# A change to a kernel

A Trainium2 kernel in raw Bass for eight cores. Each change is traced through the code before it is run; then its result is given, and at the end why.

## The kernel

This version passes the check below. Parts that the changes do not touch are left out, as marked.

~~~python
from contextlib import ExitStack
import concourse.bass as bass
from concourse import mybir
P = 128
BANK = 512
F32 = mybir.dt.float32
F32R = mybir.dt.float32r
BF16 = mybir.dt.bfloat16
ALU = mybir.AluOpType
ACT = mybir.ActivationFunctionType
AX_X = mybir.AxisListType.X
CORES = 8
B, S, D = 8, 128, 256
KC = D // P
NH0, NKV0, HD0 = 16, 4, 128
GH = NH0 // NKV0
NE, TOPK, INTER = 32, 8, 96
# ... lines 18 to 20 left out
GW = EG * INTER
GT = GW // P
NH1 = 16
HD1 = D // NH1
HC = P // HD1
HB = 4
VW = HD1 + 1
LAST1 = D - HB * HD1
HIDDEN = 4 * D
HALF = HIDDEN // 2
QUARTER = HIDDEN // 4
POOLS = 208
QUADRANT = 32
HP = QUADRANT // HD1
HT = HIDDEN // P
RND = 12582912.0
LN_EPS, RMS_EPS = 1e-5, 1e-6
WGU = 2 * KC * GW
WDN = GT * D
WM = WGU + WDN
LEAD = 4
# ... lines 42 to 48 stand in the diff
    (0, D), (D, D), (2 * D, HIDDEN), (2 * D + HIDDEN, HIDDEN), (2 * D + 2 * HIDDEN, D)))
ROWS = 3 * D + 2 * HIDDEN
K_MADE, K_SQ, K_SUMS, K_NORM, K_SCALED, K_TURNED, K_KEPT = range(1, 8)
SIGNALS = """
x_in ctx_in cols_in mask_in bk_in wk_in wv_in gate_in wkv1_in wqp_in bias1_in wf_in0 wf_in1 wf_in2 out_stored
ident ones bk_zeroed head_mask powers key_scale
# ... lines 55 to 59 left out
k1_made k1_kept v1_made v1_kept v1_ready pair_mask keys1
wqp_scale wqp_ready wqp_turned wqp_kept wp_split units_zeroed
wsum gamma_made gamma_ready wf_raw wf_clipped wf_ready
x3_scale x3_ready x3_turned x3_kept q1_made q1_kept0 q1_kept1 s1 s1_max s1_exp p1_turned p1_kept0 p1_kept1
pv1 o1_made o1_by_127 o_ready o_turned o1_kept out1 x2_biased x3_added
# ... lines 65 to 68 left out
def build(nc, io, out):
    with ExitStack() as ctx:
        room = ctx
        def sb(name, shape, dt=F32):
            return room.enter_context(nc.sbuf_tensor(name, shape, dt))
        psum = ctx.enter_context(nc.psum_tensor("psum", [P, 8 * BANK], F32))
        bank = [psum[:, i * BANK:(i + 1) * BANK] for i in range(8)]
# ... lines 76 to 81 left out
        cols = sb("cols", [P, COLS])
        mask = sb("mask", [P, S])
        gate_t = sb("gate_t", [P, KC, NE])
        wkv1 = sb("wkv1", [P, KC, 2 * D])
        wqp = sb("wqp", [P, 2 * KC, D])
# ... lines 87 to 89 left out
        ident = sb("ident", [P, P])
        ones = sb("ones", [P, P])
# ... lines 92 to 99 left out
        w_scale = sb("w_scale", [P, 2 * KC])
# ... lines 101 to 143 left out
        share = sb("share", [P, TOPK])
        cum = sb("cum", [P, TOPK])
        kept = sb("kept", [P, TOPK])
        left = sb("left", [P, TOPK])
# ... lines 148 to 154 stand in the diff
        amax = sb("amax", [P, 4])
        scale = sb("scale", [P, 4])
        inv = sb("inv", [P, 4])
        low = sb("low", [P, 4])
        whole = sb("whole", [P, D])
        centred = sb("centred", [P, D])
        nmax1 = sb("nmax1", [P, NH1])
        rinv1 = sb("rinv1", [P, NH1])
# ... lines 163 to 169 left out
        v1b = sb("v1b", [P, NH1, VW])
# ... lines 171 to 185 left out
        wdl = sb("wdl", [P, WDN], F32R)
        wgh = sb("wgh", [P, 2, WGU], F32R)
        wgl = sb("wgl", [P, 2, WGU], F32R)
        hh = sb("hh", [P, 2, GW], F32R)
# ... lines 190 to 197 stand in the diff
        wp_hi = sb("wp_hi", [P, KC, D], F32R)
        wp_lo = sb("wp_lo", [P, KC, D], F32R)
        o1_127 = sb("o1_127", [P, D])
        attention1.close()
        room = ctx
        units = sb("units", [P, 3 * QUADRANT])
        units_t = sb("units_t", [3 * QUADRANT, P], F32R)
        gate_b = sb("gate_b", [3 * QUADRANT, HIDDEN], F32R)
# ... lines 206 to 209 left out
        hid_rnd = sb("hid_rnd", [P, HIDDEN])
        hid_t = sb("hid_t", [P, HT, S], BF16)
        y = sb("y", [P, D])
        SA, SB, TURN, QA, QB, PT, OT, ACC = 0, 7, 2, 4, 5, 6, 3, 1
# ... lines 214 to 226 stand in the diff
                engine.wait_ge(s["h_split"], SPLIT_DOWN.index(g) + 1)
            else:
                engine.wait_ge(s["h_kept"], WHOLE_DOWN.index(g) + 1)
        def turned_bank(g):
            return bank[0] if g >= LEAD and g % 2 == 0 else bank[TURN]
        def down_place(g):
            if g < LEAD:
                return wdh[:, :], wdl[:, :]
            i, half = divmod(g - LEAD, 2)
            at = slice(half * WDN, (half + 1) * WDN)
            return wgh[:, i, at], wgl[:, i, at]
        by_head = lambda a, n: a.rearrange("p (h e) -> p h e", h=n)
        spread = lambda a, n: a.rearrange("p (h o) -> p h o", o=1).broadcast_to([P, a.shape[1], n])
        heads = lambda g: slice(g * GH, (g + 1) * GH)
        @block.sync
        def _(sp):
            sp.dma_start(x[:, :], io["x"]).then_inc(s["x_in"], 16)
            sp.dma_start(wkv0[:, 0], io["wk0"]).then_inc(s["wk_in"], 16)
            for g in range(NKV0):
                sp.dma_start(wq[:, g], io["wq"][g]).then_inc(wq_in[g], 16)
                if g == 0:
                    sp.dma_start(cols[:, :], io["cols"]).then_inc(s["cols_in"], 16)
# ... lines 249 to 253 left out
            sp.dma_start(wkv1[:, :, :], io["wkv1"]).then_inc(s["wkv1_in"], 16)
            sp.dma_start(gate_t[:, :, :], io["gate_t"]).then_inc(s["gate_in"], 16)
            sp.dma_start(wqp[:, :, :], io["wqp"]).then_inc(s["wqp_in"], 16)
# ... lines 257 to 266 left out
        def _(pe):
            def turn(to, src, n, signal):
                for c in range(n):
                    last = nc.tensor.transpose(to[:, c * P:(c + 1) * P], src[:, c * P:(c + 1) * P], ident[:, :])
                last.then_inc(s[signal], 1)
            def keep_clock(n, to):
                for _ in range(n):
                    nc.tensor.matmul(to[:, 0:P], ones[:, :], ones[:, :], start=True, stop=True)
            pe.wait_ge(s["ones"], 1)
            keep_clock(WARM_START, bank[QA])
            pe.wait_ge(s["ident"], 2)
# ... lines 278 to 346 left out
            def keys1():
# ... lines 348 to 387 left out
            def weight_sizes(first, end):
                pe.wait_ge(s["wsum"], end)
                nc.tensor.matmul(bank[SB][:, first:end], ones[:, :], wsum[:, first:end], start=True, stop=True).then_inc(s["gamma_made"], 1)
# ... lines 391 to 410 left out
            def gate_up(g):
# ... lines 412 to 415 left out
                if g == 1:
                    pe.wait_ge(s["v1_kept"], 1)
                    pe.wait_ge(s["wqp_kept"], 2)
                if g == 2:
                    pe.wait_ge(s["gamma_ready"], 1)
                if g >= 3:
                    pe.wait_ge(s["weighed"], g - 2)
                if g >= LEAD:
                    pe.wait_ge(s["x_lo"], 1)
                    for half in range(2):
                        pe.wait_ge(s["wgu_lo"], 2 * (g - LEAD) + half + 1)
                        for c in range(KC):
                            at = slice((half * KC + c) * GW, (half * KC + c + 1) * GW)
                            high, low = wgh[:, g % 2, at], wgl[:, g % 2, at]
                            to = gu_bank[g % 3][half][:, 0:GW]
# ... lines 431 to 435 left out
                for half in range(2):
                    for c in range(KC):
                        at = (half * KC + c) * GW
                        last = nc.tensor.matmul(gu_bank[g % 3][half][:, 0:GW], xn_t[:, 1, c, :], wm[:, g, at:at + GW],
                                                start=c == 0, stop=c == KC - 1)
                last.then_inc(s["gate_up"], 1)
            def turn_hidden(g):
# ... lines 443 to 452 left out
                turn(turned_bank(g), h0[:, g % 3], GT, "h_turned")
            def down(g):
                wait_kept(pe, g)
                to = bank[ACC][:, 0:D]
                if g not in SPLIT_DOWN:
                    for t in range(GT):
                        at = WGU + t * D
                        last = nc.tensor.matmul(to, h0_t[:, g % 2, t * P:(t + 1) * P], wm[:, g, at:at + D],
                                                start=False, stop=g == NG - 1 and t == GT - 1)
                else:
                    pe.wait_ge(s["wdn_lo"], SPLIT_DOWN.index(g) + 1)
                    place = down_place(g)
                    for t in range(GT):
                        high, low = (w[:, t * D:(t + 1) * D] for w in place)
                        h_high, h_low = (h[:, g % 2, t * P:(t + 1) * P] for h in (hh, hl))
                        nc.tensor.matmul(to, h_high, high, start=False, stop=False)
                        nc.tensor.matmul(to, h_high, low, start=False, stop=False)
                        last = nc.tensor.matmul(to, h_low, high, start=False, stop=g == NG - 1 and t == GT - 1)
# ... lines 471 to 478 left out
                down(g)
            for g in range(NG - AHEAD, NG):
                if g + 1 < NG:
                    turn_hidden(g + 1)
# ... lines 483 to 540 stand in the diff
            pe.wait_ge(s["wp_split"], 2)
            for part in (wp_hi, wp_lo):
                for c in range(KC):
                    last = nc.tensor.matmul(bank[0][:, 0:D], o1_t[:, c, :], part[:, c, :], start=part is wp_hi and c == 0,
                                            stop=part is wp_lo and c == KC - 1)
            last.then_inc(s["out1"], 1)
            keep_clock(WARM_NORM, bank[5])
            pe.wait_ge(s["x4_ready"], 1)
            turn(bank[TURN], whole, KC, "x4_turned")
            pe.wait_ge(s["x4_kept"], 1)
            pe.wait_ge(s["wf_ready"], 2)
            for half in range(2):
                at = slice(half * HALF, (half + 1) * HALF)
                for c in range(KC):
                    last = nc.tensor.matmul(s1_bank[2 + half], x4_t[:, c, :], w_ffn[:, 1, c * HIDDEN:][:, at],
                                            start=c == 0, stop=c == KC - 1)
                    if half == 0 and c == 0:
                        pe.wait_ge(s["x4_ready"], 2)
                        nc.tensor.transpose(bank[TURN][0:3 * QUADRANT, 0:P], units[:, :], ident[:, :]).then_inc(s["x4_turned"], 1)
                last.then_inc(s["mm_val"], 1)
                for c in range(KC):
                    nc.tensor.matmul(s1_bank[half], x4_t[:, c, :], w_ffn[:, 0, c * HIDDEN:][:, at], start=c == 0, stop=False)
# ... lines 563 to 565 left out
                nc.tensor.matmul(s1_bank[half], units_t[:, :], gate_b[:, at], start=False, stop=True).then_inc(s["mm_gate"], 1)
            keep_clock(WARM_HIDDEN, bank[TURN])
            for quarter, signal, n in ((0, "h_ready0", 1), (3, "h_ready1", 1), (1, "h_ready0", 2), (2, "h_ready0", 2)):
                pe.wait_ge(s[signal], n)
                turn(bank[H_BANK[quarter]], hid_rnd[:, quarter * QUARTER:(quarter + 1) * QUARTER], QUARTER // P, "hid_turned")
            pe.wait_ge(s["wf_ready"], 3)
            for i, (quarter, signal, n) in enumerate(((0, "hid_kept1", 1), (3, "hid_kept0", 1), (1, "hid_kept1", 2), (2, "hid_kept0", 2))):
                pe.wait_ge(s[signal], n)
                for r in range(HT // 4):
                    c = quarter * HT // 4 + r
                    last = nc.tensor.matmul(bank[ACC][:, 0:D], hid_t[:, c, :], w_ffn[:, 2, c * D:(c + 1) * D],
# ... lines 577 to 579 left out
        def _(dve):
            steps = [0]
            def chained(ins):
                steps[0] += 1
                ins.then_inc(s["chain"], 1)
                dve.wait_ge(s["chain"], steps[0])
            def moments(n, src):
# ... lines 587 to 589 left out
            def variance(n):
                i = n - 1
                nc.vector.tensor_scalar(vpe[:, i:i + 1], mv[:, i, 1:2], LN_EPS, None, ALU.add).then_inc(s[f"vpe{n}"], 1)
# ... lines 593 to 596 left out
            def normed_and_quantised(n, src, i, floor):
                a = amax[:, i:i + 1]
                moments(n, src)
                nc.vector.tensor_scalar(low[:, i:i + 1], mv[:, n - 1, 1:2], LN_EPS, floor ** 2, ALU.add, ALU.mult).then_inc(s[f"vpe{n}"], 1)
                ins = nc.vector.tensor_scalar(centred[:, :], src, mv[:, n - 1, 0:1], None, ALU.subtract)
                variance(n)
                chained(ins)
                chained(nc.vector.tensor_reduce(a, centred[:, :], AX_X, ALU.max, apply_absolute_value=True))
                dve.wait_ge(s[f"rstd{n}"], 1)
                chained(nc.vector.tensor_scalar(a, a, 1.0 / 127.0, low[:, i:i + 1], ALU.mult, ALU.max))
                inverse = nc.vector.reciprocal(inv[:, i:i + 1], a)
                if n == 3:
                    dve.wait_ge(s["rstd3"], 2)
                    nc.vector.tensor_scalar(scale[:, i:i + 1], a, rstd[:, n - 1:n], None, ALU.mult).then_inc(s["x3_scale"], 1)
                chained(inverse)
                return nc.vector.tensor_scalar(whole[:, :], centred[:, :], inv[:, i:i + 1], RND, ALU.mult, ALU.add)
            nc.vector.memset(ones[:, :], 1.0).then_inc(s["ones"], 1)
# ... lines 614 to 618 left out
            dve.wait_ge(s["cols_in"], 16)
# ... lines 620 to 622 left out
            nc.vector.tensor_reduce(pair_mask[:, :], head_mask[:, :].rearrange("p (i j) -> p j i", j=HP), AX_X, ALU.add
                                    ).then_inc(s["pair_mask"], 1)
            def key_sums():
                dve.wait_ge(s["keys0"], K_SQ)
                chained(nc.vector.tensor_reduce(k_sum[:, 0, :], by_head(k_sq[:, :], NKV0), AX_X, ALU.add))
                nc.vector.tensor_scalar(k_sum[:, 1, :], k_sum[:, 0, :], HD0 * RMS_EPS, None, ALU.add).then_inc(s["keys0"], 1)
            def scale_keys():
                dve.wait_ge(s["keys0"], K_NORM)
                nc.vector.tensor_tensor(by_head(k_scaled[:, :], NKV0), by_head(bank[SA], NKV0), spread(k_norm[:, :], HD0),
                                        ALU.mult).then_inc(s["keys0"], 1)
            def keep_queries(g):
                dve.wait_ge(s["q_made"], g + 1)
                nc.vector.tensor_tensor(by_head(q_t[:, g, :], GH), by_head(q_bank[g % 2], GH),
                                        spread(cols[:, g * GH:(g + 1) * GH], S), ALU.add).then_inc(s["q_kept"], 1)
            def query_sums(g):
                dve.wait_ge(s["ssq"], g + 1)
                nc.vector.tensor_scalar(q_eps[:, heads(g)], bank[TURN][:, D + g * GH:D + (g + 1) * GH], HD0 * RMS_EPS, None,
                                        ALU.add).then_inc(s["q_eps"], 1)
            def masked_scores(g):
# ... lines 642 to 647 left out
                for r in range(GH):
                    h = g * GH + r
                    last = nc.vector.scalar_tensor_tensor(sc[:, g % 2, r * S:(r + 1) * S], s_bank[g % 2][:, r * S:(r + 1) * S],
                                                          q_norm[:, h:h + 1], mask[:, :], ALU.mult, ALU.add)
                last.then_inc(s["scores_read"], 1)
            def largest_scores(g):
                dve.wait_ge(s["scores_read"], g + 1)
                nc.vector.tensor_reduce(nmax[:, heads(g)], by_head(sc[:, g % 2], GH), AX_X, ALU.max, negate=True
# ... lines 656 to 659 left out
            def scales_of_wqp():
                dve.wait_ge(s["wqp_in"], 16)
                for j in range(2):
                    last = nc.vector.tensor_reduce(w_amax[:, j * KC:(j + 1) * KC], wqp[:, j * KC:(j + 1) * KC, :], AX_X, ALU.max,
                                                   apply_absolute_value=True)
                chained(last)
                chained(nc.vector.tensor_scalar(w_scale[:, :], w_amax[:, :], 1.0 / 127.0, 1e-8, ALU.mult, ALU.max))
                nc.vector.reciprocal(w_inv[:, :], w_scale[:, :]).then_inc(s["wqp_scale"], 1)
            def dequantised_wqp():
                dve.wait_ge(s["wqp_scale"], 1)
# ... lines 670 to 676 stand in the diff
                dve.wait_ge(s["pv"], g + 1)
                if g >= 2:
                    dve.wait_ge(s["y0"], g - 1)
                nc.vector.tensor_scalar(o_t[:, g % 2], bank[OT], cols[:, BV0][:, g:g + 1], None, ALU.add).then_inc(s["o_kept"], 1)
# ... lines 681 to 708 left out
            nc.vector.tensor_tensor(x1[:, :], x[:, :], bank[ACC][:, 0:D], ALU.add).then_inc(s["x1_added"], 1)
# ... lines 710 to 712 left out
            nc.vector.tensor_scalar(xn[:, :], x1[:, :], mv[:, 1, 0:1], None, ALU.subtract).then_inc(s["xn2"], 1)
            nc.vector.tensor_scalar(vpe[:, 1:2], mv[:, 1, 1:2], LN_EPS, None, ALU.add).then_inc(s["vpe2"], 1)
            def gammas(n, at):
                dve.wait_ge(s["gamma_made"], n)
                chained(nc.vector.tensor_scalar(gamma[:, at], bank[SB][:, at], 1.0 / (D * HIDDEN), 1e-5, ALU.mult, ALU.max))
                nc.vector.reciprocal(ginv[:, at], gamma[:, at]).then_inc(s["gamma_ready"], 1)
            def low_x():
                dve.wait_ge(s["x_hi"], 1)
                nc.vector.tensor_tensor(xl[:, :, :], xn_t[:, 1], xh[:, :, :].bitcast(F32), ALU.subtract).then_inc(s["x_lo"], 1)
            gammas(1, slice(0, 2))
# ... lines 723 to 726 left out
            nc.vector.tensor_tensor(r_max[:, :], r_max[:, :], rstd[:, 1:2], ALU.mult).then_inc(s["r_max"], 1)
# ... lines 728 to 748 left out
            def weighed_gate_times_up(g):
# ... lines 750 to 752 left out
                for e in range(EG):
                    at = slice(e * INTER, (e + 1) * INTER)
# ... lines 755 to 757 left out
            def clipped_wf(j):
                dve.wait_ge(s["wf_raw"], j + 1)
                nc.vector.tensor_scalar(wf[:, j, :], wf[:, j, :], RND + 1.0, RND - 1.0, ALU.min, ALU.max).then_inc(s["wf_clipped"], 1)
            def ternary_wf(j):
                dve.wait_ge(s["wf_clipped"], j + 1)
                nc.vector.tensor_scalar(w_ffn[:, j, :], wf[:, j, :], RND, None, ALU.subtract).then_inc(s["wf_ready"], 1)
            def low_gate_up(g, half):
                dve.wait_ge(s["wgu_hi"], 2 * (g - LEAD) + half + 1)
                at = slice(half * WGU // 2, (half + 1) * WGU // 2)
                nc.vector.tensor_tensor(wgl[:, g % 2, at], wm[:, g, at], wgh[:, g % 2, at].bitcast(F32), ALU.subtract
                                        ).then_inc(s["wgu_lo"], 1)
            def low_down(g):
                dve.wait_ge(s["wdn_hi"], SPLIT_DOWN.index(g) + 1)
                high, low = down_place(g)
                nc.vector.tensor_tensor(low, wm[:, g, WGU:], high.bitcast(F32), ALU.subtract).then_inc(s["wdn_lo"], 1)
            def low_hidden(g):
                dve.wait_ge(s["h_hi"], SPLIT_DOWN.index(g) + 1)
                nc.vector.tensor_tensor(hl[:, g % 2, :], turned_bank(g)[:, 0:GW], hh[:, g % 2, :].bitcast(F32), ALU.subtract
# ... lines 776 to 802 left out
            weighed_gate_times_up(7)
            low_down(6)
            low_hidden(6)
            clipped_wf(1)
# ... lines 807 to 825 stand in the diff
                nc.vector.tensor_tensor(by_head(o1[:, h * HD1:(h + n) * HD1], n), part[:, :, 0:HD1], spread(rinv1[:, h:h + n], HD1),
                                        ALU.mult).then_inc(s["o1_made"], 1)
            largest1(0)
            largest1(1)
            largest1(2)
            keep_probs1(0)
            largest1(3)
            keep_probs1(1)
            ternary_wf(1)
# ... lines 835 to 841 stand in the diff
            weighted_values(NH1 - HB, HB, bank[LATE])
            dve.wait_ge(s["o1_made"], 2)
            chained(nc.vector.tensor_reduce(amax[:, 1:2], o1[:, LAST1:], AX_X, ALU.max, apply_absolute_value=True))
            chained(nc.vector.reciprocal(inv[:, 1:2], amax[:, 1:2]))
            dve.wait_ge(s["o1_by_127"], 2)
            nc.vector.tensor_scalar(whole[:, :], o1_127[:, :], inv[:, 1:2], RND, ALU.mult, ALU.add).then_inc(s["o_ready"], 1)
            scaled = nc.vector.tensor_scalar(scale[:, 1:2], amax[:, 1:2], 1.0 / 127.0, None, ALU.mult)
# ... lines 849 to 851 left out
            nc.vector.scalar_tensor_tensor(x3[:, :], bank[0][:, 0:D], scale[:, 1:2], x2b[:, :], ALU.mult, ALU.add
                                           ).then_inc(s["x3_added"], 1)
            dve.wait_ge(s["x3_added"], 1)
            normed_and_quantised(4, x3[:, :], 2, 1e-5 / 127.0).then_inc(s["x4_ready"], 1)
            dve.wait_ge(s["rstd4"], 2)
            for j in range(2):
                last = nc.vector.scalar_tensor_tensor(unit[:, j:j + 1], amax[:, 2:3], rstd[:, 3:4], gamma[:, j:j + 1], ALU.mult, ALU.mult)
# ... lines 859 to 862 left out
            for row in range(2):
                nc.vector.tensor_copy(units[:, row * QUADRANT:row * QUADRANT + 1], unit_hi[:, :].bitcast(F32))
            nc.vector.tensor_tensor(units[:, 2 * QUADRANT:2 * QUADRANT + 1], inv_unit[:, :], unit_hi[:, :].bitcast(F32), ALU.subtract
                                    ).then_inc(s["x4_ready"], 1)
            chained(nc.vector.memset(hid[:, HIDDEN + 1:], 1e-5))
            halves = [slice(half * HALF, (half + 1) * HALF) for half in range(2)]
            for half in range(2):
                dve.wait_ge(s["mm_val"], half + 1)
                nc.vector.scalar_tensor_tensor(val[:, halves[half]], bank[6 + half], unit[:, 1:2], bias1[:, BVAL][:, halves[half]],
                                               ALU.mult, ALU.add).then_inc(s["val_biased"], 1)
            def hidden(half):
                dve.wait_ge(s["gate_silu"], half + 1)
                dve.wait_ge(s["val_biased"], half + 1)
                at = slice(half * HALF + POOLS, (half + 1) * HALF)
                nc.vector.tensor_tensor(hid[:, at], gate_s[:, at], val[:, at], ALU.mult).then_inc(s["hid_dve"], 1)
            largest = lambda to, src: nc.vector.tensor_reduce(to, src, AX_X, ALU.max, apply_absolute_value=True)
# ... lines 879 to 881 left out
            first = largest(hid[:, HIDDEN:HIDDEN + 1], hid[:, 0:HALF])
            hidden(1)
            chained(first)
# ... lines 885 to 890 left out
            for at in (slice(0, QUARTER), slice(QUARTER, 3 * QUARTER)):
                nc.vector.tensor_scalar(hid_rnd[:, at], hid_127[:, at], inv[:, 3:4], RND, ALU.mult, ALU.add).then_inc(s["h_ready0"], 1)
            nc.vector.tensor_scalar(unit[:, 2:3], amax[:, 3:4], gamma[:, 2:3], 1.0 / 127.0, ALU.mult, ALU.mult)
            for i, quarter in ((1, 3), (3, 2)):
                dve.wait_ge(s["hid_turned"], i + 1)
                nc.vector.tensor_scalar(turned_place(quarter), turned_quarter(quarter), RND, None, ALU.subtract).then_inc(s["hid_kept0"], 1)
            dve.wait_ge(s["ffn_out"], 1)
            dve.wait_ge(s["x3_biased"], 1)
            nc.vector.scalar_tensor_tensor(y[:, :], bank[ACC][:, 0:D], unit[:, 2:3], x3b[:, :], ALU.mult, ALU.add).then_inc(s["done"], 1)
        @block.scalar
        def _(act):
# ... lines 902 to 904 left out
            act.wait_ge(s["ones"], 1)
            nc.scalar.activation(seen[:, 0:1], ones[:, 0:1], ACT.Exp)
            def keep_x(n):
                act.wait_ge(s[f"x{n}_turned"], 1)
                nc.scalar.activation(xn_t[:, n - 1], by_head(bank[TURN][:, 0:D], KC), ACT.Copy).then_inc(s[f"x{n}_kept"], 1)
            def keep_keys():
                act.wait_ge(s["keys0"], K_TURNED)
                act.wait_ge(s["key_scale"], 1)
                nc.scalar.activation(k_t[:, :], bank[PT], ACT.Copy, scale=key_scale[:, 0:1]).then_inc(s["keys0"], 1)
# ... lines 914 to 918 left out
            def exps(g):
# ... lines 920 to 922 left out
                for r in range(GH):
                    h = g * GH + r
                    last = nc.scalar.activation(prob[:, g % 2, r * S:(r + 1) * S], sc[:, g % 2, r * S:(r + 1) * S], ACT.Exp,
                                                bias=nmax[:, h:h + 1], accum_out=rsum[:, h:h + 1])
                last.then_inc(s["exps"], 1)
            def keep_probs(g):
# ... lines 929 to 931 left out
                nc.scalar.activation(p_t[:, g % 2], bank[PT], ACT.Copy).then_inc(s["p_kept"], 1)
            def keep_out(g):
# ... lines 934 to 936 left out
                nc.scalar.activation(o_t[:, g % 2], bank[OT], ACT.Identity, bias=cols[:, BV0][:, g:g + 1]).then_inc(s["o_kept"], 1)
            keep_x(1)
            act.wait_ge(s["keys0"], K_MADE)
            nc.scalar.activation(k_sq[:, :], bank[SA], ACT.Square).then_inc(s["keys0"], 1)
# ... lines 941 to 944 left out
            act.wait_ge(s["cols_in"], 16)
# ... lines 946 to 949 left out
            nc.scalar.activation(v[:, :], bank[ACC], ACT.Copy).then_inc(s["v_kept"], 1)
# ... lines 951 to 957 left out
            def sizes(j):
                act.wait_ge(s[f"wf_in{j}"], 16)
                act.wait_ge(s["q_made"], NKV0)
                if j == 2:
                    act.wait_ge(s["down"], 1)
                    own, src = wm[:, 0, 0:KC * HIDDEN], wf[:, j, :]
                else:
                    own, src = wq[:, j * KC:(j + 1) * KC], wf[:, j, :].rearrange("p (g c n) -> p g c n", g=KC, c=KC)
                nc.scalar.activation(own, src, ACT.Abs, accum_out=wsum[:, j:j + 1]).then_inc(s["wsum"], 1)
            act.wait_ge(s["k1_made"], 1)
            for c in range(KC):
                last = nc.scalar.activation(k1_t[:, c, :], bank[QA][:, c * S:(c + 1) * S], ACT.Identity, bias=cols[:, BK1][:, c:c + 1])
# ... lines 970 to 972 left out
            act.wait_ge(s["v1_made"], 1)
            nc.scalar.activation(v1[:, :], bank[QB][:, 0:D], ACT.Copy).then_inc(s["v1_kept"], 1)
            keep_x(2)
            act.wait_ge(s["x2_kept"], 1)
# ... lines 977 to 983 stand in the diff
            def silus(g):
                act.wait_ge(s["gate_up"], g + 1)
                if g >= 2:
                    act.wait_ge(s["weighed"], g - 1)
                nc.scalar.activation(silu[:, g % 2, :], gu_bank[g % 3][0][:, 0:GW], ACT.Silu, scale=rstd[:, 1:2]).then_inc(s["silu"], 1)
            def keep_hidden(g):
# ... lines 990 to 992 left out
                if g not in SPLIT_DOWN:
                    nc.scalar.activation(h0_t[:, g % 2, :], turned_bank(g)[:, 0:GW], ACT.Copy).then_inc(s["h_kept"], 1)
                else:
                    nc.scalar.activation(hh[:, g % 2, :], turned_bank(g)[:, 0:GW], ACT.Copy).then_inc(s["h_hi"], 1)
            def high_gate_up(g, half):
# ... lines 998 to 1000 left out
                at = slice(half * WGU // 2, (half + 1) * WGU // 2)
                nc.scalar.activation(wgh[:, g % 2, at], wm[:, g, at], ACT.Copy).then_inc(s["wgu_hi"], 1)
            def high_down(g):
# ... lines 1004 to 1008 left out
                nc.scalar.activation(down_place(g)[0], wm[:, g, WGU:], ACT.Copy).then_inc(s["wdn_hi"], 1)
            def raw_wf(j):
                act.wait_ge(s["gamma_ready"], 2 if j == 2 else 1)
                nc.scalar.activation(wf[:, j, :], wf[:, j, :], ACT.Copy, bias=RND, scale=ginv[:, j:j + 1]).then_inc(s["wf_raw"], 1)
# ... lines 1013 to 1038 left out
            silus(7)
            keep_hidden(5)
            high_down(6)
            keep_hidden(6)
            sizes(2)
# ... lines 1044 to 1065 stand in the diff
                act.wait_ge(s["o1_made"], n)
                nc.scalar.activation(o1_127[:, at], o1[:, at], ACT.Copy, scale=127.0).then_inc(s["o1_by_127"], 1)
            act.wait_ge(s["o_turned"], 1)
            nc.scalar.activation(o1_t[:, :, :], by_head(bank[TURN][:, 0:D], KC), ACT.Copy, bias=-RND).then_inc(s["o1_kept"], 1)
            nc.scalar.activation(seen[:, 1:2], ident[:, 0:1], ACT.Silu)
            act.wait_ge(s["wf_clipped"], 3)
            nc.scalar.activation(w_ffn[:, 2, :], wf[:, 2, :], ACT.Copy, bias=-RND).then_inc(s["wf_ready"], 1)
            act.wait_ge(s["x4_turned"], 1)
            nc.scalar.activation(x4_t[:, :, :], by_head(bank[TURN][:, 0:D], KC), ACT.Copy, bias=-RND).then_inc(s["x4_kept"], 1)
            act.wait_ge(s["x4_turned"], 2)
            nc.scalar.activation(units_t[:, :], bank[TURN][0:3 * QUADRANT, 0:P], ACT.Copy).then_inc(s["x4_kept"], 1)
            for half in range(2):
                act.wait_ge(s["mm_gate"], half + 1)
                nc.scalar.activation(gate_s[:, half * HALF:(half + 1) * HALF], s1_bank[half], ACT.Silu, scale=unit[:, 0:1]
                                     ).then_inc(s["gate_silu"], 1)
            for half in range(2):
                at = slice(half * HALF, (half + 1) * HALF)
                act.wait_ge(s["hid_dve"], half + 1)
                act.wait_ge(s["hid_pool"], half + 1)
                nc.scalar.activation(hid_127[:, at], hid[:, at], ACT.Copy, scale=127.0).then_inc(s["hid_by_127"], 1)
            act.wait_ge(s["h_inv"], 1)
            act.wait_ge(s["hid_by_127"], 2)
            nc.scalar.activation(hid_rnd[:, 3 * QUARTER:], hid_127[:, 3 * QUARTER:], ACT.Copy, bias=RND, scale=inv[:, 3:4]
                                 ).then_inc(s["h_ready1"], 1)
            for i, quarter in ((0, 0), (2, 1)):
                act.wait_ge(s["hid_turned"], i + 1)
                nc.scalar.activation(turned_place(quarter), turned_quarter(quarter), ACT.Copy, bias=-RND).then_inc(s["hid_kept1"], 1)
        @block.gpsimd
        def _(pool):
            nc.gpsimd.memset(ident[:, :], 0.0).then_inc(s["ident"], 1)
            nc.gpsimd.memset(pos_half[:, :], 0.5).then_inc(s["powers"], 1)
            nc.gpsimd.memset(neg_half[:, :], -0.5).then_inc(s["powers"], 1)
            pool.wait_ge(s["ident"], 1)
            nc.gpsimd.affine_select(out=ident[:, :], in_=ident[:, :], compare_op=ALU.not_equal, fill=1.0,
                                    base=0, pattern=[[-1, P]], channel_multiplier=1).then_inc(s["ident"], 1)
# ... lines 1101 to 1106 left out
            nc.gpsimd.memset(head_mask[:, :], float(HD1) ** -0.5).then_inc(s["head_mask"], 1)
            pool.wait_ge(s["head_mask"], 1)
            nc.gpsimd.affine_select(out=head_mask[:, :], in_=head_mask[:, :], compare_op=ALU.is_ge, fill=0.0,
                                    base=0, pattern=[[-HD1, HC]], channel_multiplier=1).then_inc(s["head_mask"], 1)
            pool.wait_ge(s["head_mask"], 2)
            nc.gpsimd.affine_select(out=head_mask[:, :], in_=head_mask[:, :], compare_op=ALU.is_ge, fill=0.0,
                                    base=HD1 - 1, pattern=[[HD1, HC]], channel_multiplier=-1).then_inc(s["head_mask"], 1)
# ... lines 1114 to 1116 left out
            def normed_probs(g):
# ... lines 1118 to 1120 left out
                nc.gpsimd.tensor_tensor(by_head(probn[:, g % 2], GH), by_head(prob[:, g % 2], GH), spread(rinv[:, heads(g)], S),
                                        ALU.mult).then_inc(s["probs"], 1)
# ... lines 1123 to 1127 left out
            normed_probs(0)
            query_norms(3)
            normed_probs(1)
            normed_probs(2)
            normed_probs(3)
# ... lines 1133 to 1138 stand in the diff
                spread_keys(c)
            inverse_std(2)
            pool.wait_ge(s["gate_up"], 1)
            nc.gpsimd.memset(v1b[:, :, HD1:VW], 1.0)
            pool.wait_ge(s["weighed"], NG)
# ... lines 1144 to 1146 left out
            nc.gpsimd.tensor_tensor(v1b[:, :, 0:HD1], by_head(v1[:, :], NH1), by_head(bias1[:, BV1], NH1), ALU.add).then_inc(s["v1_ready"], 1)
            def floor_and_inverse_std(n, i):
                pool.wait_ge(s[f"vpe{n}"], 1)
                nc.gpsimd.tensor_tensor(low[:, i:i + 1], low[:, i:i + 1], pos_half[:, :], ALU.pow).then_inc(s[f"rstd{n}"], 1)
                inverse_std(n, 2)
# ... lines 1152 to 1158 stand in the diff
            nc.gpsimd.tensor_tensor(low_row, bias1[QUADRANT:QUADRANT + 1, BG], low_row.bitcast(F32), ALU.subtract
                                    ).then_inc(s["gate_b_split"], 1)
            pool.wait_ge(s["gate_b_split"], 2)
            floor_and_inverse_std(4, 2)
            pool.wait_ge(s["x4_ready"], 2)
            nc.gpsimd.tensor_tensor(x3b[:, :], x3[:, :], bias1[:, BO], ALU.add).then_inc(s["x3_biased"], 1)
            for half in range(2):
                pool.wait_ge(s["gate_silu"], half + 1)
                pool.wait_ge(s["val_biased"], half + 1)
                at = slice(half * HALF, half * HALF + POOLS)
                nc.gpsimd.tensor_tensor(hid[:, at], gate_s[:, at], val[:, at], ALU.mult).then_inc(s["hid_pool"], 1)
def lay_out(i):
    import numpy as np
    a = {n: np.asarray(w) for n, w in i.items()}
# ... lines 1173 to 1185 stand in the diff
    shared = {
# ... lines 1187 to 1194 stand in the diff
    }
    shared = {f"in_{n}": np.ascontiguousarray(w) for n, w in shared.items()}
    return [{**shared, "in_x": np.ascontiguousarray(a["x"][b]), "in_ctx_t": np.ascontiguousarray(chunked(a["ctx_2048"][b].T))}
            for b in range(CORES)]
def kernel(**inputs):
    import numpy as np
# ... lines 1201 to 1208 left out
    return np.stack([r.results[b]["out"] for b in range(CORES)])
~~~

## The check

Each version is built for the chip and then run in the instruction-level simulator with its race detector on. The run must end, and the outputs must be finite and agree with the reference within bounds. A version can fail by a data race, a semaphore race, a deadlock, NaN or inf, wrong values, a read of memory that it has not written, or a refusal by the build. The simulator fills memory that was never written with NaN and refuses most reads of bytes that still belong to an earlier tile.

## Change 1, to the kernel above

~~~diff
--- before.py
+++ after.py
@@ -42,7 +42,7 @@
 AHEAD = 3
 SPLIT_DOWN = (1, 3, 4, 5, 6)
 WHOLE_DOWN = tuple(g for g in range(NG) if g not in SPLIT_DOWN)
-WARM_START, WARM_KEYS, WARM_QUERY, WARM_MAXIMA, WARM_NORM, WARM_PROBS, WARM_LAST, WARM_OUT, WARM_HIDDEN = 11, 1, 12, 6, 15, 2, 1, 6, 15
+WARM_START, WARM_KEYS, WARM_QUERY, WARM_MAXIMA, WARM_NORM, WARM_PROBS, WARM_OUT, WARM_HIDDEN = 11, 1, 9, 1, 15, 2, 6, 15
 BQ0, BV0, QN, KN, BQ1, BK1 = (slice(a, a + n) for a, n in ((0, NH0), (16, NKV0), (20, 1), (21, 1), (22, KC), (24, KC)))
 COLS = 26
 BV1, BP, BG, BVAL, BO = (slice(a, a + n) for a, n in (
@@ -148,7 +148,9 @@
         find = sb("find", [P, TOPK])
         comb = sb("comb", [P, NE])
         kd = sb("kd", [P, KC, HP, S])
-        wqp_t = sb("wqp_t", [P, 2, KC, D])
+        wq_whole = sb("wq_whole", [P, KC, D], BF16)
+        wp_t = sb("wp_t", [P, KC, D])
+        q1_bias = sb("q1_bias", [P, KC, S])
         gamma = sb("gamma", [P, 3])
         ginv = sb("ginv", [P, 3])
         w_ffn = sb("w_ffn", [P, 3, KC * HIDDEN], BF16)
@@ -190,8 +192,9 @@
         hl = sb("hl", [P, 2, GW], F32R)
         split.close()
         room = attention1
-        x_dq = sb("x_dq", [P, D])
-        x3_t = sb("x3_t", [P, KC, S])
+        diag = sb("diag", [P, S])
+        token_scale = sb("token_scale", [P, S])
+        x3_t = sb("x3_t", [P, KC, S], BF16)
         q1_t = sb("q1_t", [P, KC, S])
         prob1 = sb("prob1", [P, NH1, S])
         p1_t = sb("p1_t", [P, 4, HB * S])
@@ -214,13 +217,14 @@
         q_bank = (bank[QA], bank[QB])
         s_bank = (bank[SA], bank[SB])
         gu_bank = ((bank[3], bank[4]), (bank[5], bank[6]), (bank[7], bank[0]))
-        p1_bank = (bank[0], bank[3])
+        score_bank = ((bank[4], bank[5], bank[6], bank[7]), (bank[0], bank[1], bank[2], bank[3]))
+        p1_bank = (bank[4], bank[5], bank[6], bank[7])
         q1_bank = (bank[3], bank[0])
         s1_bank = (bank[4], bank[5], bank[6], bank[7])
         H_BANK = (0, 4, 5, 3)
         turned_quarter = lambda i: by_head(bank[H_BANK[i]][:, 0:QUARTER], QUARTER // P)
         turned_place = lambda i: hid_t[:, i * HT // 4:(i + 1) * HT // 4, :]
-        LATE = 6
+        EARLY, LATE = 4, 5
         block = ctx.enter_context(nc.Block())
         def wait_kept(engine, g):
             if g in SPLIT_DOWN:
@@ -483,58 +487,62 @@
                 down(g)
                 if g == NG - 2:
                     weight_sizes(2, 3)
-            keep_clock(WARM_QUERY, bank[5])
+            quadrant = lambda j: slice(j * QUADRANT, (j + 1) * QUADRANT)
+            place = lambda j, c: score_bank[c][j][:, 0:HP * S]
+            def biased_scores1(c):
+                for j in range(4):
+                    nc.tensor.matmul(place(j, c), q1_bias[quadrant(j), c, :], kd[quadrant(j), c, :, :], start=True, stop=False)
+            pe.wait_ge(s["keys1"], KC)
+            pe.wait_ge(s["gamma_ready"], 2)
+            biased_scores1(0)
+            keep_clock(WARM_QUERY, bank[TURN])
             pe.wait_ge(s["x3_ready"], 1)
-            turn(bank[TURN], x_dq, KC, "x3_turned")
+            turn(bank[TURN], whole, KC, "x3_turned")
             pe.wait_ge(s["x3_kept"], 1)
+            pe.wait_ge(s["x2_biased"], 1)
+            nc.tensor.matmul(bank[ACC][:, 0:S], ones[:, :], diag[:, :], start=True, stop=True).then_inc(s["x3_turned"], 1)
+            pe.wait_ge(s["x3_kept"], 2)
             pe.wait_ge(s["wqp_kept"], 2)
             for j in range(KC):
                 for c in range(KC):
-                    last = nc.tensor.matmul(q1_bank[j][:, 0:S], wqp_t[:, 0, c, j * P:(j + 1) * P], x3_t[:, c, :],
+                    last = nc.tensor.matmul(q1_bank[j][:, 0:S], wq_whole[:, c, j * P:(j + 1) * P], x3_t[:, c, :],
                                             start=c == 0, stop=c == KC - 1)
                 last.then_inc(s["q1_made"], 1)
             def scores1(c):
                 pe.wait_ge(s[f"q1_kept{c}"], 1)
-                pe.wait_ge(s["keys1"], c + 1)
-                pe.wait_ge(s["gamma_ready"], 2)
                 for j in range(4):
-                    rows = slice(j * QUADRANT, (j + 1) * QUADRANT)
-                    last = nc.tensor.matmul(s1_bank[j][:, c * HP * S:(c + 1) * HP * S], q1_t[rows, c, :], kd[rows, c, :, :],
-                                            start=True, stop=True)
-                    if c == KC - 1:
-                        last.then_inc(s["s1"], 1)
+                    last = nc.tensor.matmul(place(j, c), q1_t[quadrant(j), c, :], kd[quadrant(j), c, :, :], start=False, stop=True)
+                last.then_inc(s["s1"], 1)
             def turn_probs1(j):
                 pe.wait_ge(s["s1_exp"], j + 1)
-                if j >= 2:
-                    pe.wait_ge(s[f"p1_kept{j % 2}"], j // 2)
                 for r in range(HB):
-                    last = nc.tensor.transpose(p1_bank[j % 2][:, r * S:(r + 1) * S], prob1[:, j * HB + r, :], ident[:, :])
+                    last = nc.tensor.transpose(p1_bank[j][:, r * S:(r + 1) * S], prob1[:, j * HB + r, :], ident[:, :])
                 last.then_inc(s["p1_turned"], 1)
             def attend1(j):
                 pe.wait_ge(s[f"p1_kept{j % 2}"], j // 2 + 1)
                 if j == 0:
                     pe.wait_ge(s["v1_ready"], 1)
-                    pe.wait_ge(s["x2_biased"], 1)
                 for r in range(HB):
                     h = j * HB + r
-                    to = bank[ACC][:, h * VW:(h + 1) * VW] if j < 3 else bank[LATE][:, r * VW:(r + 1) * VW]
+                    to = bank[EARLY][:, h * VW:(h + 1) * VW] if j < 3 else bank[LATE][:, r * VW:(r + 1) * VW]
                     last = nc.tensor.matmul(to, p1_t[:, j, r * S:(r + 1) * S],
                                             v1b[:, h, :], start=True, stop=True)
                 last.then_inc(s["pv1"], 1)
-            for c in range(KC):
-                scores1(c)
-            keep_clock(WARM_MAXIMA, bank[TURN])
+            scores1(0)
+            pe.wait_ge(s["q1_kept1"], 1)
+            keep_clock(WARM_MAXIMA, bank[0])
+            biased_scores1(1)
+            scores1(1)
             turn_probs1(0)
-            keep_clock(WARM_PROBS, bank[TURN])
+            keep_clock(WARM_PROBS, bank[5])
             turn_probs1(1)
             attend1(0)
             turn_probs1(2)
             attend1(1)
             turn_probs1(3)
             attend1(2)
-            keep_clock(WARM_LAST, bank[TURN])
             attend1(3)
-            keep_clock(WARM_OUT, bank[5])
+            keep_clock(WARM_OUT, bank[6])
             pe.wait_ge(s["o_ready"], 1)
             turn(bank[TURN], whole, KC, "o_turned")
             pe.wait_ge(s["o1_kept"], 1)
@@ -670,7 +678,9 @@
                 for r in range(2 * KC):
                     last = nc.vector.tensor_scalar(wqp[:, r, :], wqp[:, r, :], w_inv[:, r:r + 1], RND, ALU.mult, ALU.add)
                 chained(last)
-                for r in range(2 * KC):
+                for r in range(KC):
+                    nc.vector.tensor_scalar(wqp[:, r, :], wqp[:, r, :], RND, None, ALU.subtract)
+                for r in range(KC, 2 * KC):
                     last = nc.vector.tensor_scalar(wqp[:, r, :], wqp[:, r, :], RND, w_scale[:, r:r + 1], ALU.subtract, ALU.mult)
                 last.then_inc(s["wqp_ready"], 1)
             def keep_out(g):
@@ -807,19 +817,24 @@
             gammas(2, slice(2, 3))
             dve.wait_ge(s["down"], NG)
             x2 = bank[ACC][:, 0:D]
-            chained(normed_and_quantised(3, x2, 0, 1e-8))
-            dve.wait_ge(s["x3_scale"], 1)
-            nc.vector.tensor_scalar(x_dq[:, :], whole[:, :], RND, scale[:, 0:1], ALU.subtract, ALU.mult).then_inc(s["x3_ready"], 1)
+            normed_and_quantised(3, x2, 0, 1e-8).then_inc(s["x3_ready"], 1)
             nc.vector.tensor_tensor(x2b[:, :], x2, bias1[:, BP], ALU.add).then_inc(s["x2_biased"], 1)
-            dve.wait_ge(s["q1_made"], 2)
-            nc.vector.tensor_scalar(q1_t[:, 1, :], q1_bank[1][:, 0:S], cols[:, BQ1][:, 1:2], None, ALU.add).then_inc(s["q1_kept1"], 1)
-            def largest1(j):
-                dve.wait_ge(s["s1"], j + 1)
-                nc.vector.tensor_reduce(nmax1[:, j * HB:(j + 1) * HB], by_head(s1_bank[j], HB), AX_X, ALU.max, negate=True
-                                        ).then_inc(s["s1_max"], 1)
+            dve.wait_ge(s["x3_turned"], 2)
+            chained(nc.vector.tensor_copy(token_scale[:, :], bank[ACC][:, 0:S]))
+            for c in range(KC):
+                dve.wait_ge(s["q1_made"], c + 1)
+                nc.vector.scalar_tensor_tensor(q1_t[:, c, :], q1_bank[c][:, 0:S], w_scale[:, c:c + 1], token_scale[:, :],
+                                               ALU.mult, ALU.mult).then_inc(s[f"q1_kept{c}"], 1)
+            def largest1(n):
+                c, pair = divmod(n, 2)
+                dve.wait_ge(s["s1"], c + 1)
+                first = (0 if c else 4) + 2 * pair
+                four = psum[:, first * BANK:(first + 2) * BANK].rearrange("p (j u k) -> p j u k", j=2, u=4)[:, :, 0:HP]
+                nc.vector.tensor_reduce(nmax1[:, n * HB:(n + 1) * HB].rearrange("p (j i) -> p j i", j=2), four, AX_X, ALU.max,
+                                        negate=True).then_inc(s["s1_max"], 1)
             def keep_probs1(j):
                 dve.wait_ge(s["p1_turned"], j + 1)
-                nc.vector.tensor_copy(p1_t[:, j, :], p1_bank[j % 2]).then_inc(s[f"p1_kept{j % 2}"], 1)
+                nc.vector.tensor_copy(p1_t[:, j, :], p1_bank[j]).then_inc(s[f"p1_kept{j % 2}"], 1)
             def weighted_values(h, n, sums):
                 part = sums[:, 0:n * VW].rearrange("p (h d) -> p h d", h=n)
                 chained(nc.vector.reciprocal(rinv1[:, h:h + n], part[:, :, HD1]))
@@ -835,7 +850,7 @@
             chained(nc.vector.memset(o1[:, D + 1:], 127.0 * 1e-8))
             keep_probs1(3)
             dve.wait_ge(s["pv1"], 3)
-            weighted_values(0, NH1 - HB, bank[ACC])
+            weighted_values(0, NH1 - HB, bank[EARLY])
             dve.wait_ge(s["o1_made"], 1)
             chained(nc.vector.tensor_reduce(o1[:, D:D + 1], o1[:, 0:LAST1], AX_X, ALU.max, apply_absolute_value=True))
             dve.wait_ge(s["pv1"], 4)
@@ -977,7 +992,7 @@
             nc.scalar.activation(xh[:, :, :], xn_t[:, 1], ACT.Copy).then_inc(s["x_hi"], 1)
             for j in range(2):
                 act.wait_ge(s["wqp_turned"], j + 1)
-                nc.scalar.activation(wqp_t[:, j], by_head(bank[(SA, PT)[j]], KC), ACT.Copy).then_inc(s["wqp_kept"], 1)
+                nc.scalar.activation((wq_whole, wp_t)[j][:, :, :], by_head(bank[(SA, PT)[j]], KC), ACT.Copy).then_inc(s["wqp_kept"], 1)
             act.wait_ge(s["r_max"], 1)
             nc.scalar.activation(r_ex[:, :], bank[TURN][:, D:D + NE], ACT.Exp, bias=r_max[:, 0:1], scale=rstd[:, 1:2], accum_out=r_sum[:, 0:1]
                                  ).then_inc(s["ex"], 1)
@@ -1044,22 +1059,24 @@
             keep_hidden(7)
             nc.scalar.activation(seen[:, 0:1], ident[:, 0:1], ACT.Exp)
             act.wait_ge(s["down"], NG)
-            nc.scalar.activation(wp_hi[:, :, :], wqp_t[:, 1], ACT.Copy).then_inc(s["wp_split"], 1)
+            nc.scalar.activation(wp_hi[:, :, :], wp_t[:, :, :], ACT.Copy).then_inc(s["wp_split"], 1)
             raw_wf(2)
+            act.wait_ge(s["x3_scale"], 1)
+            nc.scalar.activation(diag[:, :], ident[:, :], ACT.Copy, scale=scale[:, 0:1]).then_inc(s["x3_kept"], 1)
             act.wait_ge(s["x3_turned"], 1)
-            nc.scalar.activation(x3_t[:, :, :], by_head(bank[TURN][:, 0:D], KC), ACT.Copy).then_inc(s["x3_kept"], 1)
-            act.wait_ge(s["q1_made"], 1)
-            nc.scalar.activation(q1_t[:, 0, :], q1_bank[0][:, 0:S], ACT.Identity, bias=cols[:, BQ1][:, 0:1]).then_inc(s["q1_kept0"], 1)
-            def exps1(j):
-                act.wait_ge(s["s1_max"], j + 1)
+            nc.scalar.activation(x3_t[:, :, :], by_head(bank[TURN][:, 0:D], KC), ACT.Copy, bias=-RND).then_inc(s["x3_kept"], 1)
+            def exps1(n):
+                act.wait_ge(s["s1_max"], n + 1)
+                c, pair = divmod(n, 2)
                 for r in range(HB):
-                    h = j * HB + r
-                    last = nc.scalar.activation(prob1[:, h, :], s1_bank[j][:, r * S:(r + 1) * S], ACT.Exp, bias=nmax1[:, h:h + 1])
+                    h = n * HB + r
+                    src = score_bank[c][2 * pair + r // HP][:, r % HP * S:(r % HP + 1) * S]
+                    last = nc.scalar.activation(prob1[:, h, :], src, ACT.Exp, bias=nmax1[:, h:h + 1])
                 last.then_inc(s["s1_exp"], 1)
             for j in range(4):
                 exps1(j)
             act.wait_ge(s["p1_turned"], 3)
-            nc.scalar.activation(p1_t[:, 2, :], p1_bank[0], ACT.Copy).then_inc(s["p1_kept0"], 1)
+            nc.scalar.activation(p1_t[:, 2, :], p1_bank[2], ACT.Copy).then_inc(s["p1_kept0"], 1)
             act.wait_ge(s["bias1_in"], 16)
             nc.scalar.activation(gate_b[:, :], bias1[0:3 * QUADRANT, BG], ACT.Copy).then_inc(s["gate_b_split"], 1)
             for n, at in ((1, slice(0, LAST1)), (2, slice(LAST1, D))):
@@ -1133,6 +1150,8 @@
             def spread_keys(c):
                 keys = k1_t[:, c, :].rearrange("p (o e) -> p o e", o=1).broadcast_to([P, HP, S])
                 nc.gpsimd.tensor_tensor(kd[:, c], keys, spread(pair_mask[:, :], S), ALU.mult).then_inc(s["keys1"], 1)
+            pool.wait_ge(s["cols_in"], 16)
+            nc.gpsimd.tensor_copy(q1_bias[:, :, :], spread(cols[:, BQ1], S))
             pool.wait_ge(s["pair_mask"], 1)
             pool.wait_ge(s["k1_kept"], 1)
             for c in range(KC):
@@ -1152,7 +1171,7 @@
             floor_and_inverse_std(3, 0)
             pool.wait_ge(s["x3_ready"], 1)
             pool.wait_ge(s["wp_split"], 1)
-            nc.gpsimd.tensor_tensor(wp_lo[:, :, :], wqp_t[:, 1], wp_hi[:, :, :].bitcast(F32), ALU.subtract).then_inc(s["wp_split"], 1)
+            nc.gpsimd.tensor_tensor(wp_lo[:, :, :], wp_t[:, :, :], wp_hi[:, :, :].bitcast(F32), ALU.subtract).then_inc(s["wp_split"], 1)
             pool.wait_ge(s["wp_split"], 2)
             pool.wait_ge(s["gate_b_split"], 1)
             low_row = gate_b[QUADRANT:QUADRANT + 1, :]
@@ -1173,13 +1192,10 @@
     def chunked(w):
         return w.reshape(-1, P, w.shape[1]).transpose(1, 0, 2)
     wq = chunked(a["L0_xattn_Wq"]).reshape(P, KC, NKV0, GH * HD0).transpose(2, 0, 1, 3)
-    c, p = np.divmod(np.arange(D), P)
-    own = (HB * (p // QUADRANT) + HP * c + p % QUADRANT // HD1) * HD1 + p % HD1
-    wkv1 = np.concatenate([a["L1_xattn_wkv"][:D][own], a["L1_xattn_wkv"][D:]])
     cols = np.concatenate([
         a["L0_xattn_bq"].reshape(NH0, HD0).T, a["L0_xattn_bv"].reshape(NKV0, HD0).T,
         a["L0_xattn_qn_w"][:, None], a["L0_xattn_kn_w"][:, None],
-        a["L1_xattn_bq"][own].reshape(KC, P).T, a["L1_xattn_bkv"][:D][own].reshape(KC, P).T], axis=1)
+        a["L1_xattn_bq"].reshape(KC, P).T, a["L1_xattn_bkv"][:D].reshape(KC, P).T], axis=1)
     gu = a["L0_ffn_gate_up_proj"]
     inner = [w.reshape(NG, GW, KC, P).transpose(0, 3, 2, 1).reshape(NG, P, KC * GW) for w in (gu[:, :INTER], gu[:, INTER:])]
     down = a["L0_ffn_down_proj"].transpose(0, 2, 1).reshape(NG, GT, P, D).transpose(0, 2, 1, 3).reshape(NG, P, GT * D)
@@ -1187,8 +1203,8 @@
         "wk0": chunked(a["L0_xattn_Wk"]), "wv0": chunked(a["L0_xattn_Wv"]), "wq": wq, "wo": chunked(a["L0_xattn_Wo"]),
         "bk": a["L0_xattn_bk"][None], "cols": cols, "mask": a["mask_1xSxS2_ff0"][0],
         "gate_t": chunked(a["L0_ffn_gate_weight"].T), "wm": np.concatenate([*inner, down], axis=2),
-        "wkv1": chunked(wkv1.T),
-        "wqp": np.concatenate([w.reshape(KC, P, D) for w in (a["L1_xattn_wq"][own], a["L1_xattn_wp"])]).transpose(1, 0, 2),
+        "wkv1": chunked(a["L1_xattn_wkv"].T),
+        "wqp": np.concatenate([w.reshape(KC, P, D) for w in (a["L1_xattn_wq"], a["L1_xattn_wp"])]).transpose(1, 0, 2),
         "gate_w": chunked(a["L1_ffn_gate_w"].T).reshape(P, -1), "val_w": chunked(a["L1_ffn_val_w"].T).reshape(P, -1),
         "out_w": chunked(a["L1_ffn_out_w"].T).reshape(P, -1),
         "bias1": np.concatenate([a["L1_xattn_bkv"][D:], a["L1_xattn_bp"], a["L1_ffn_gate_b"], a["L1_ffn_val_b"], a["L1_ffn_out_b"]]),
~~~

### Trace

1. The diff, hunk by hunk.
- Constants: `WARM_QUERY` 9, `WARM_MAXIMA` 1, `WARM_LAST` gone.
- Buffers: `wqp_t` becomes `wq_whole` (BF16), `wp_t`, `q1_bias`; `x_dq` becomes `diag` and `token_scale`; `x3_t` turns BF16.
- Banks: `score_bank` is 4-7 for c=0 and 0-3 for c=1; `p1_bank` is 4-7; `EARLY, LATE = 4, 5`.
- PE: `biased_scores1`, a `ones` by `diag` product in ACC, `scores1` with `start=False`, `s1` raised once per c, some waits dropped.
- DVE: wq stays whole; `x3_ready` moves to `whole`; `token_scale`, both `q1_t` chunks, `largest1`, `keep_probs1` change.
- ACT: split `wqp_kept` targets, `diag`, `x3_t`, `exps1`, `p1_bank[2]`.
- Pool: writes `q1_bias`; `wp_lo` reads `wp_t`.
- Host: the `own` permutation goes.

2. Space. `wqp_t` held 2·2·256·4 = 4096 bytes. Its successors hold 1024 + 2048 + 1024 = 4096. In `attention1`, 2048 bytes become 512 + 512 + 512 = 1536. There is no growth.

3. Does the 512-byte shift break an overlap with tensors allocated after `attention1.close()`? If the freed region is reused from its base, `units` takes 0-384, `units_t` 384-896, `gate_b` 896-4992. Counted from `diag`, whose start is in left-out lines, the new `attention1` has `diag` 0-512, `token_scale` to 1024, `x3_t` to 1536, `q1_t` to 2560, then `prob1` at 512 bytes a head. ACT writes `gate_b` after `act.wait_ge(s["p1_turned"], 3)`, when heads 0-11 have been transposed. The read of `token_scale` precedes `q1_kept`, and PE passes that before any `p1_turned`. The zeroing of `units` is in left-out lines; it cannot precede the last write of the buffer it overlays if it is to survive.

4. Weight scales. `wqp[:, r, :]` for r=0,1 becomes whole numbers of at most 127, exact in BF16. Row r·128+p is output feature r·128+p. The product for `q1_bank[j]` yields feature j·128+p, and DVE applies `w_scale[:, c:c+1]` with c=j. The scale matches. Both matmul operands are BF16 and the PSUM output is fp32. `wp` rows r=2,3 keep the scaled form, and `last` is the final one, so `wqp_ready` covers all four.

5. Token scale. `diag[k, s]` is `ident[k, s]*scale[k]`, so `ones.T @ diag` gives `scale[s]` on every partition, the layout that `q1_t` needs. ACT reads `scale[:, 0:1]` after `x3_scale` ≥ 1, which DVE raises inside `normed_and_quantised`. `whole` carries RND; ACT removes it with `bias=-RND` into BF16, exact.

6. Handshake of step 5. ACT: `diag` gives `x3_kept` 1; then it waits for `x3_turned` 1; `x3_t` gives 2. PE: the turn gives `x3_turned` 1; it waits for `x3_kept` 1 and `x2_biased` 1; the product gives `x3_turned` 2; it waits for `x3_kept` 2. Each semaphore has one incrementing engine here, and no cycle exists. Does the product overwrite x2 in ACC while DVE reads it? `x2b` is DVE's last read of x2, it raises `x2_biased`, and ScalarE/VectorE queues are strict FIFO by the Trainium skill's PSUM page. It closes.

7. `q1_bias` has no increment of its own. PE reads it after `pe.wait_ge(s["keys1"], KC)`. Pool issues the copy before both `spread_keys`. The GPSIMD page says consecutive Pool instructions are no barrier between cores, so does the wait cover the copy? Each core takes its own share in order, and the second `keys1` increment needs all eight cores' completion, writes drained. Every core has then finished the earlier copy. No Pool instruction reads `q1_bias`. Source: `cols_in` ≥ 16 is awaited first. The shape is [128, 2, 128], spread from two columns. The buffer sits beside `kd`, before `gamma`; its room's start is in left-out lines.

8. Bias product, c=0: banks 4, 5, 6, 7, 256 columns each, row tile 32j in bank 4+j. Are their old readers done? Groups 6 and 7 used banks 3,4 and 5,6, and group 5 used 7,0. All of `weighed` lies behind the down products through `h0`. Bank 7 also held the third weight size; `gamma_ready` 2 orders its read. `gammas(2, ...)` stands before DVE's `down` wait and `weight_sizes(2, 3)` before PE's last down, so the new wait cannot cycle.

9. Does anything clear the open groups in 4-7? The clock matmuls and the turn go to bank 2, the product to 1, q1 to 3 and 0. `scores1(0)` then adds with `start=False` on the same columns and row tiles. The bits are set there, so it accumulates. The sum is (scaled q + bias)·k, as before.

10. c=1: PE waits `q1_kept1` before touching bank 0. DVE has by then read banks 3, 0 and 1, and ACT has read bank 2 (`x3_kept` 2). Clock matmul in 0, then bias with `start=True` on 0-3, then scores. In each bank one row tile of the bias and score products writes, so two of their row tiles never share a bank.

11. Heads. Natural order puts head 8c+2j+i in chunk c, quadrant j, half i. `largest1(0)` reads banks 4,5 and heads 0-3; `largest1(1)` banks 6,7; `largest1(2)` banks 0,1 and heads 8-11; `largest1(3)` banks 2,3. The view [P,2,4,128] cut to [P,2,2,128] reads only the written 256 columns. `exps1(2)`, r=3: h=11, bank 1, second half. This agrees. The K rows and biases lose the same permutation, while v and wp were natural already.

12. Signals: `s1` reaches 1, then 2; `largest1` waits c+1. `s1_max` and `s1_exp` still reach 4. DVE runs three maxima before `keep_probs1(0)`; the third needs only `scores1(1)`, which precedes PE's `s1_exp` wait. There is no deadlock.

13. Probability banks. `turn_probs1(0)` writes bank 4 after `exps1(0)` has read 4,5, so the clock matmuls in 5 are also free. Turn 1 writes 5, turn 2 writes 6 (last read by `exps1(1)`), turn 3 writes 7. The dropped `p1_kept` wait guarded reused banks, and each turn now has its own. `attend1(0)` writes bank 4 after `p1_kept0` 1, which is DVE's copy from it. `attend1(3)` writes bank 5 after `p1_kept1` 2. Final clock matmuls in 6 follow ACT's copy, `p1_kept0` 2.

14. Is `p1_kept0`, raised by DVE and ACT, ambiguous? ACT's copy waits for `p1_turned` 3, and PE reaches that turn only after `attend1(0)` saw DVE's increment. It is ordered.

15. Engine overlap in banks: DVE maxima on 6,7 beside exps on 4,5; maxima on 2,3 beside exps on 0,1; DVE copies 4 and 5 while ACT reads 6,7 or later pairs; DVE copies 7 beside ACT on 6; DVE reads 4 while PE writes 5. All disjoint. Later `WARM_NORM` in bank 5 follows `o_ready`, after DVE's read of LATE.

16. Legality: `scalar_tensor_tensor` has one PSUM tensor, `token_scale` in SBUF and a pointer scalar. Pool touches SBUF only. Outputs of 256 columns fit a bank.

17. Forecast: no fault is found. The riskiest new access is the bias product with c=1 onto banks 0-3, closed by `pe.wait_ge(s["q1_kept1"], 1)` with `x3_kept` 2. Residual doubt lies in left-out lines, namely the room of `q1_bias` and the zeroing of `units`.

Verdict before the run: it passes the check (chance of passing: 85 in 100).

### Result

The version passed the check.

## Why change 1 passed

A near version failed with a data race:

~~~text
PsumBankConflict: PSUM bank conflict (core 0): DVE READ(psum) and the earlier PE WRITE(psum) both use PSUM bank 4, partitions 0-31, and nothing orders them: the earlier instruction is PE instruction #312 and engine DVE is only synchronized with PE instructions through #311.
Prior Instruction I-531 :  PE Matmult wait:S[q1_kept1]>=1 out=[dt.float32@psum_set+2304:[[4096, 128], [1, 256]]] in=[dt.float32@kd_set+256:[[512, 32], [1, 256]], dt.float32@q1_t_set+128:[[256, 32], [1, 128]]] start_tensor_calc=False stop_tensor_calc=True tile_size=(32, 128) tile_position=(0, 0) 
[cut]
~~~

From that version to this one (the hunks that bear on the fault; 5 others are left out):

~~~diff
--- before.py
+++ after.py
@@ -218,5 +218,6 @@
         s_bank = (bank[SA], bank[SB])
         gu_bank = ((bank[3], bank[4]), (bank[5], bank[6]), (bank[7], bank[0]))
-        p1_bank = (bank[0], bank[3])
+        score_bank = ((bank[4], bank[5], bank[6], bank[7]), (bank[0], bank[1], bank[2], bank[3]))
+        p1_bank = (bank[4], bank[5], bank[6], bank[7])
         q1_bank = (bank[3], bank[0])
         s1_bank = (bank[4], bank[5], bank[6], bank[7])
@@ -488,10 +489,11 @@
                     weight_sizes(2, 3)
             quadrant = lambda j: slice(j * QUADRANT, (j + 1) * QUADRANT)
-            place = lambda j, c: s1_bank[j][:, c * HP * S:(c + 1) * HP * S]
+            place = lambda j, c: score_bank[c][j][:, 0:HP * S]
+            def biased_scores1(c):
+                for j in range(4):
+                    nc.tensor.matmul(place(j, c), q1_bias[quadrant(j), c, :], kd[quadrant(j), c, :, :], start=True, stop=False)
             pe.wait_ge(s["keys1"], KC)
             pe.wait_ge(s["gamma_ready"], 2)
-            for c in range(KC):
-                for j in range(4):
-                    nc.tensor.matmul(place(j, c), q1_bias[quadrant(j), c, :], kd[quadrant(j), c, :, :], start=c == 0, stop=False)
+            biased_scores1(0)
             keep_clock(WARM_QUERY, bank[TURN])
             pe.wait_ge(s["x3_ready"], 1)
@@ -523,16 +523,17 @@
                 if j == 0:
                     pe.wait_ge(s["v1_ready"], 1)
-                    pe.wait_ge(s["x2_biased"], 1)
                 for r in range(HB):
                     h = j * HB + r
-                    to = bank[ACC][:, h * VW:(h + 1) * VW] if j < 3 else bank[LATE][:, r * VW:(r + 1) * VW]
+                    to = bank[EARLY][:, h * VW:(h + 1) * VW] if j < 3 else bank[LATE][:, r * VW:(r + 1) * VW]
                     last = nc.tensor.matmul(to, p1_t[:, j, r * S:(r + 1) * S],
                                             v1b[:, h, :], start=True, stop=True)
                 last.then_inc(s["pv1"], 1)
-            for c in range(KC):
-                scores1(c)
-            keep_clock(WARM_MAXIMA, bank[TURN])
+            scores1(0)
+            pe.wait_ge(s["q1_kept1"], 1)
+            keep_clock(WARM_MAXIMA, bank[0])
+            biased_scores1(1)
+            scores1(1)
             turn_probs1(0)
-            keep_clock(WARM_PROBS, bank[TURN])
+            keep_clock(WARM_PROBS, bank[5])
             turn_probs1(1)
             attend1(0)
@@ -828,10 +829,11 @@
                 c, pair = divmod(n, 2)
                 dve.wait_ge(s["s1"], c + 1)
-                four = psum[:, 4 * BANK:8 * BANK].rearrange("p (j c i k) -> p j c i k", j=4, c=KC, i=HP)[:, 2 * pair:2 * pair + 2, c]
+                first = (0 if c else 4) + 2 * pair
+                four = psum[:, first * BANK:(first + 2) * BANK].rearrange("p (j u k) -> p j u k", j=2, u=4)[:, :, 0:HP]
                 nc.vector.tensor_reduce(nmax1[:, n * HB:(n + 1) * HB].rearrange("p (j i) -> p j i", j=2), four, AX_X, ALU.max,
                                         negate=True).then_inc(s["s1_max"], 1)
             def keep_probs1(j):
                 dve.wait_ge(s["p1_turned"], j + 1)
-                nc.vector.tensor_copy(p1_t[:, j, :], p1_bank[j % 2]).then_inc(s[f"p1_kept{j % 2}"], 1)
+                nc.vector.tensor_copy(p1_t[:, j, :], p1_bank[j]).then_inc(s[f"p1_kept{j % 2}"], 1)
             def weighted_values(h, n, sums):
                 part = sums[:, 0:n * VW].rearrange("p (h d) -> p h d", h=n)
@@ -1069,11 +1071,11 @@
                 for r in range(HB):
                     h = n * HB + r
-                    at = (c * HP + r % HP) * S
-                    last = nc.scalar.activation(prob1[:, h, :], s1_bank[2 * pair + r // HP][:, at:at + S], ACT.Exp, bias=nmax1[:, h:h + 1])
+                    src = score_bank[c][2 * pair + r // HP][:, r % HP * S:(r % HP + 1) * S]
+                    last = nc.scalar.activation(prob1[:, h, :], src, ACT.Exp, bias=nmax1[:, h:h + 1])
                 last.then_inc(s["s1_exp"], 1)
             for j in range(4):
                 exps1(j)
             act.wait_ge(s["p1_turned"], 3)
-            nc.scalar.activation(p1_t[:, 2, :], p1_bank[0], ACT.Copy).then_inc(s["p1_kept0"], 1)
+            nc.scalar.activation(p1_t[:, 2, :], p1_bank[2], ACT.Copy).then_inc(s["p1_kept0"], 1)
             act.wait_ge(s["bias1_in"], 16)
             nc.scalar.activation(gate_b[:, :], bias1[0:3 * QUADRANT, BG], ACT.Copy).then_inc(s["gate_b_split"], 1)
~~~

The easiest place to break is the second half of the scores. `scores1(0)` raises `s1` to 1 and `largest1(0)` waits only for that, while PE goes on to `scores1(1)`.

In the near version `place` put both chunks in `s1_bank[j]`, so chunk 1 wrote columns 256 to 511 of the banks whose first half DVE was reading. Its message names that write: `psum_set+2304` is 4·512 + 256, bank 4, partitions 0-31, with `wait:S[q1_kept1]>=1` and operand `kd_set+256`. DVE was synchronized only through PE #311, and the write is #312. The reader is likely `largest1(0)`. The columns are disjoint, but the PSUM page makes any two engines in one bank and quadrant a collision, whatever the address.

`score_bank = ((bank[4], bank[5], bank[6], bank[7]), (bank[0], bank[1], bank[2], bank[3]))` keeps this right. Chunk 1 now goes to banks 0-3 while DVE and ACT read chunk 0 in banks 4-7. `largest1` and `exps1` follow with `first = (0 if c else 4) + 2 * pair` and `src = score_bank[c]...`.

Banks 0-3 are free by then. `pe.wait_ge(s["q1_kept1"], 1)` follows DVE's reads of banks 3, 0 and 1, and `x3_kept` at 2 follows ACT's read of bank 2.

The trace in hindsight. The forecast was right. Step 10 decided it, with the bank map of step 11: chunk 1 lands in banks 0-3 only after their readers have finished.



Step 15 says "All disjoint" but does not list the pair that broke the near version: PE writing chunk 1 in `scores1(1)` while DVE and ACT read chunk 0. The banks in steps 8, 10 and 11 imply that it is safe.

Steps 3 and 7 rested on left-out lines, for the zeroing of `units` and the room of `q1_bias`. The pass leaves no fault there in the simulator; a chip run of either is not run.

To carry over. When a signal is moved so that a reader may start after the first half of a result, check that the writer's second half goes to other PSUM banks or quadrants than those being read, or waits for the reader; disjoint columns of one bank and quadrant alone are not enough.
